# A change to a kernel

A Trainium2 kernel in raw Bass. Each change is traced through the code before it is run; then its result is given, and at the end why.

## The inputs

From the reference program:

~~~python
kernel_name = 'mk_early_fusion_d2_tok_img512_r4_e7622a'
~~~

The reference program's inputs, by name, type and shape:

~~~text
x: float32 [16, 3, 96, 96]
txt: float32 [16, 512, 128]
L0_tok_w: float32 [128, 768]
L0_tok_b: float32 [128]
L0_attn_W1: float32 [128, 640]
L0_attn_b1: float32 [640]
L0_attn_W2: float32 [256, 128]
L0_attn_b2: float32 [128]
L0_attn_gamma: float32 [2, 128]
L0_attn_beta: float32 [2, 128]
L0_attn_norm_scale: float32 []
L0_ffn_W_router: float32 [128, 32]
L0_ffn_b_router: float32 [32]
L0_ffn_W_up: float32 [8, 128, 341]
L0_ffn_b_up: float32 [8, 341]
L0_ffn_W_down: float32 [32, 341, 128]
L0_ffn_b_down: float32 [32, 128]
L1_attn_Wqkv: float32 [384, 128]
L1_attn_gamma: float32 [384]
L1_attn_beta: float32 [384]
L1_attn_Wproj: float32 [128, 128]
L1_attn_bproj: float32 [128]
L1_ffn_ln_scale: float32 [128]
L1_ffn_ln_bias: float32 [128]
L1_ffn_shared_in_w: float32 [512, 128]
L1_ffn_shared_out_w: float32 [128, 256]
L1_ffn_shared_out_b: float32 [128]
L1_ffn_expert_in_w: float32 [512, 128]
L1_ffn_expert_out_weight: float32 [8, 128, 256]
L1_ffn_expert_out_bias: float32 [8, 128]
L1_ffn_group_gate_w: float32 [2, 128]
L1_ffn_expert_gate_w: float32 [8, 128]
L1_ffn_group_bias: float32 [2]
L1_ffn_expert_bias: float32 [8]
~~~

## The kernel

This version passes the check below. Parts that the changes do not touch are left out, as marked.

~~~python
import concourse.bass as bass
from concourse import mybir
from contextlib import ExitStack
import numpy as np
F32 = mybir.dt.float32
BF16 = mybir.dt.bfloat16
I32 = mybir.dt.int32
F32R = mybir.dt.float32r
ALU = mybir.AluOpType
ACT = mybir.ActivationFunctionType
AX = mybir.AxisListType
B = 16
P = 128
TEXT = 512
PATCHES = 36
S = TEXT + PATCHES
NT = B * S
HALF = S // 2
# ... lines 19 to 22 left out
NGRP = 4
SEG = NT // NGRP
SEGP = -(-SEG // 32) * 32
TOPK = NT // NE
BLK = 8
# ... lines 28 to 30 left out
ROUNDS = -(-TOPK // BLK)
# ... lines 32 to 36 left out
HEADS = 8
HD = 16
CT = 3
# ... lines 40 to 42 left out
NTP = TILES * P
NEX = 8
BIAS_ROWS = NE + EXPAND // P
COLS = {}
def _columns():
    at = 0
# ... lines 49 to 63 left out
def layernorm(nc, k, H, XN, variants, tag, gain=None):
    sets = NGRP
    with ExitStack() as st:
        sb = lambda n, s, d: st.enter_context(nc.sbuf_tensor(f"{tag}_{n}", s, d))
        ps = lambda n, s: st.enter_context(nc.psum_tensor(f"{tag}_{n}", s, F32))
# ... lines 69 to 76 left out
        centred, evacuated, squared, var_done, std_done, rstd_done, bc_done, scaled, joined, eps_set = (
# ... lines 78 to 86 left out
        def whole(t, i, g):
            return t[:, bass.ds(((g * NGRP) + i) * S, S)]
# ... lines 89 to 172 left out
        def _(dve):
# ... lines 174 to 178 left out
            with dve.Fori(0, sets) as i:
                for v in range(nv):
# ... lines 181 to 185 left out
                    if gain is not None and v == nv - 1:
                        nc.vector.tensor_scalar(high[:], rstd[v][:], gain, None, ALU.mult).then_inc(rstd_done, 1)
                        dve.wait_ge(rstd_done, n + 2)
                        nc.vector.scalar_tensor_tensor(low[:], rstd[v][:], gain, high[:], ALU.mult, ALU.subtract).then_inc(rstd_done, 1)
                    else:
                        nc.vector.tensor_copy(high[:], rstd[v][:]).then_inc(rstd_done, 1)
                        dve.wait_ge(rstd_done, n + 2)
                        nc.vector.tensor_tensor(low[:], rstd[v][:], high[:], ALU.subtract).then_inc(rstd_done, 1)
                for v in range(nv):
                    for g in range(NGRP):
# ... lines 196 to 199 left out
                        dst = whole(XN, i, g)
                        if v < nv - 1:
                            dst = for_h[g % 2][:]
                            dve.wait_ge(joined, joined0 + 4 * i + g + 1)
                        nc.vector.tensor_tensor(
                            dst.rearrange("p (a b) -> p a b", a=2),
                            whole(base, i, g).rearrange("p (a b) -> p a b", a=2),
# ... lines 207 to 213 stand in the diff
        parts_d = nc.dram_tensor("bias_parts", [3, BIAS_ROWS, P], BF16, kind="Internal").ap()
        bias_rest = st.enter_context(nc.sbuf_tensor("bias_rest", [BIAS_ROWS, P], F32))
        bias_part = [st.enter_context(nc.sbuf_tensor(f"bias_part{n}", [BIAS_ROWS, P], BF16)) for n in range(3)]
        img_in, text_in, const_in, embedded, evacuated, bias_in, cut, laid = (
            sem(n) for n in ("image", "text", "const", "embedded", "evacuated", "bias", "cut", "laid"))
        half = B * PATCHES // 2
        Hb = H[:, 0:NT].rearrange("p (b s) -> p b s", b=B)
        block = st.enter_context(nc.Block())
        consts = [("center", "center"), ("mean32", "mean32"), ("pick_row", "pick_row"), ("cols", "cols"),
                  ("ident", "ident"), ("W1", "W1"), ("W2", "W2"), ("same_expert", "same_expert"),
                  ("earlier_group", "earlier_group"), ("router", "router"), ("group_row", "group_row"), ("lanes", "lanes")]
        @block.sync
        def _(sp):
            sp.dma_start(bias_rest[:], x["bias_rows"]).then_inc(bias_in, 16)
            sp.dma_start(patches[:], x["patches"].rearrange("k p n -> p k n")).then_inc(img_in, 16)
            sp.dma_start(tok_w[:], x["tok_w"].rearrange("k p n -> p k n")).then_inc(img_in, 16)
            sp.dma_start(Hb[:, :, PATCHES:S], x["text"]).then_inc(text_in, 16)
            sp.wait_ge(cut, 6)
            for part in range(3):
                sp.dma_start(parts_d[part], bias_part[part][:]).then_inc(laid, 16)
            sp.wait_ge(laid, 48)
            for part in range(3):
                r = slice(32 * part, 32 * part + 1)
                sp.dma_start(k["down_b3"][r, :], parts_d[part:part + 1, 0:NE, :].rearrange("o e d -> o (e d)")).then_inc(laid, 16)
                sp.dma_start(k["b1_v3"][r, :], parts_d[part:part + 1, NE:BIAS_ROWS, :].rearrange("o e d -> o (e d)")).then_inc(laid, 16)
# ... lines 239 to 242 left out
        def _(act):
# ... lines 244 to 246 left out
            at, _ = COLS["tok_b"]
            for j in range(2):
                act.wait_ge(embedded, j + 1)
                nc.scalar.activation(Hb[:, 8 * j:8 * j + 8, 0:PATCHES],
                                     emb[j][:, 0:half].rearrange("p (b s) -> p b s", b=8),
                                     ACT.Identity, bias=k["cols"][:, at:at + 1]).then_inc(evacuated, 1)
        @block.tensor
        def _(pe):
            pe.wait_ge(img_in, 32)
            for j in range(2):
                for t in range(TOK_K):
                    last = nc.tensor.matmul(emb[j][:, 0:half], tok_w[:, t, :], patches[:, t, j * half:(j + 1) * half],
                                            start=t == 0, stop=t == TOK_K - 1)
                last.then_inc(embedded, 1)
        @block.vector
        def _(dve):
            nc.vector.memset(k["b1_v3"][:], 0.0)
            nc.vector.memset(k["down_b3"][:], 0.0).then_inc(cut, 1)
            dve.wait_ge(bias_in, 16)
            for part in range(3):
                nc.vector.tensor_copy(bias_part[part][:], bias_rest[:]).then_inc(cut, 1)
                dve.wait_ge(cut, 2 * part + 2)
                if part < 2:
                    nc.vector.tensor_tensor(bias_rest[:], bias_rest[:], bias_part[part][:], ALU.subtract).then_inc(cut, 1)
                    dve.wait_ge(cut, 2 * part + 3)
            nc.vector.memset(k["ones_bf"][:], 1.0)
# ... lines 273 to 278 stand in the diff
        ps = lambda n, s: st.enter_context(nc.psum_tensor(f"ga_{n}", s, F32))
        sem = lambda n: st.enter_context(nc.semaphore(f"ga_{n}"))
        cos = sb("cos", [P, 3, S])
        sin = sb("sin", [P, 3, 2, S])
        hs = [[sb(f"hs{p}{part}", [P, S], F32R) for part in range(2)] for p in range(2)]
# ... lines 284 to 297 left out
        zeros_set, filled = sem("zeros_set"), sem("filled")
        ukv = [sb(f"ukv{j}", [P, 2, HALF]) for j in range(2)]
        misc = ps("misc", [P, 2, 512])
        scores = [ps(f"scores{p}", [P, 2, 512]) for p in range(2)]
# ... lines 302 to 306 left out
        met, hs_low, qk_low, w_cut = sem("met"), sem("hs_low"), sem("qk_low"), sem("w_cut")
# ... lines 308 to 310 left out
        def col(name, n=0):
            at, _ = COLS[name]
# ... lines 313 to 315 left out
        def half(t, b, j):
# ... lines 317 to 333 left out
        def _(pe):
# ... lines 335 to 368 left out
            def score(b, p, g, first=False):
                j, mt = divmod(g, 3)
                m0, rows = MTILES[mt]
                if g == 0:
                    pe.wait_ge(qk_low, 2 * b + 2)
                if not first:
                    pe.wait_ge(rot_done, 6 * b + g - 1)
                for side in range(2):
                    m = slice(side * ROPE + m0, side * ROPE + m0 + rows)
                    last = split_matmul(nc, scores[g % 2][0:rows, side, 0:HALF], [part[:, m] for part in key_parts[p]],
                                        [part[:, j * HALF:(j + 1) * HALF] for part in q_parts[p]], True, True)
                last.then_inc(qk_done, 1)
            def weigh(b, p, g, first=False):
                j, mt = divmod(g, 3)
                pe.wait_ge(kern_done, 6 * b + g + 1)
                if mt == 0 and not (first and j == 0):
                    pe.wait_ge(gated, 2 * b + j)
                if g == 0:
                    pe.wait_ge(v_sb, 2 * b + 2)
                for e in range(2):
                    if mt < 2:
                        for side in range(2):
                            last = nc.tensor.matmul(kv[:, e, 0:HALF], v[p][:, mt + 2 * side, e * P:(e + 1) * P],
                                                    kern[g % 2][:, side, :], start=mt == 0 and side == 0, stop=False)
                    else:
                        last = nc.tensor.matmul(kv[:, e, 0:HALF], v[p][0:TAIL2 + tail, 4, e * P:(e + 1) * P],
                                                kern_tail[j][0:TAIL2 + tail, :], start=False, stop=True)
                last.then_inc(kv_done, 1)
            def units(b, p, first=False, final=False):
# ... lines 398 to 609 left out
def moe_first(nc, k, x, H, moe_d):
    rows_d, y_d, slots_d = moe_d
    with ExitStack() as st:
        sb = lambda n, s, d=F32: st.enter_context(nc.sbuf_tensor(n, s, d))
        L = sb("router_logits", [P, SEGP])
        with ExitStack() as lnst:
            XN = lnst.enter_context(nc.sbuf_tensor("XN2", [P, NT], F32))
# ... lines 617 to 622 left out
def token_rows(nc, k, XN, L, rows_d):
    with ExitStack() as st:
        sb = lambda n, s, d=F32: st.enter_context(nc.sbuf_tensor(f"tr_{n}", s, d))
        ps = lambda n, s: st.enter_context(nc.psum_tensor(f"tr_ps_{n}", s, F32))
        sem = lambda n: st.enter_context(nc.semaphore(f"tr_s_{n}"))
# ... lines 628 to 691 left out
        sb = lambda n, s, d=F32: st.enter_context(nc.sbuf_tensor(f"ct_{n}", s, d))
        ps = lambda n, s: st.enter_context(nc.psum_tensor(f"ct_ps_{n}", s, F32))
        sem = lambda n: st.enter_context(nc.semaphore(f"ct_s_{n}"))
        NB32 = SEGP // 32
        T = sb("turned", [P, SEGP])
        PR = sb("probs", [P, SEGP])
        V = sb("order", [P, SEGP])
# ... lines 699 to 710 left out
        top = [sb(f"top{p}", [P, BLK]) for p in range(2)]
# ... lines 712 to 727 left out
         turned, extra, met, id_free) = (sem(n) for n in ("step", "exps", "counted", "summed", "probs_out", "desc_done", "rounds_known",
                                            "id_ready", "id_sent", "lists_in", "lists_f", "turned", "extra", "met", "id_free"))
# ... lines 730 to 804 left out
            nc.vector.tensor_copy(pos[:], k["lanes"][:])
            link(nc.vector.tensor_scalar(dummy[:], k["lanes"][:], group_row[:, 1:2], float(TRASH), ALU.add, ALU.add))
# ... lines 807 to 894 left out
def run_experts(nc, k, x, idx, rows_d, y_d):
    with ExitStack() as st:
        sb = lambda n, s, d=F32: st.enter_context(nc.sbuf_tensor(f"ex_{n}", s, d))
        ps = lambda n, s: st.enter_context(nc.psum_tensor(f"ex_ps_{n}", s, F32))
        sem = lambda n: st.enter_context(nc.semaphore(f"ex_s_{n}"))
# ... lines 900 to 912 left out
        (turned, xt_out, up_done, hid_done, y_done, y_out, met, y_free, ids_kept) = (
            sem(n) for n in ("turned", "xt_out", "up_done", "hid_done", "y_done",
                             "y_out", "met", "y_free", "ids_kept"))
        met_act = sem("met_act")
# ... lines 917 to 1035 left out
def add_rows(nc, k, H, y_d):
    with ExitStack() as st:
        sem = lambda n: st.enter_context(nc.semaphore(f"ar_{n}"))
        NBUF = 4
        rows = [[st.enter_context(nc.sbuf_tensor(f"ar_rows{p}{q}", [P, 5, P], F32)) for q in range(2)] for p in range(NBUF)]
        out_ps = [st.enter_context(nc.psum_tensor(f"ar_ps{p}", [P, 2, 512], F32)) for p in range(NBUF)]
# ... lines 1042 to 1046 left out
        def _(sp):
            sp.sem_inc(turned, NBUF)
            with sp.Fori(0, B // NBUF) as i:
                for p in range(NBUF):
                    c = NBUF * i + p
                    sp.wait_ge(turned, c + 1)
                    for q in range(2):
                        at = c * S
# ... lines 1055 to 1076 left out
        def _(dve):
            with dve.Fori(0, B // NBUF) as i:
                for p in range(NBUF):
                    c = NBUF * i + p
                    dve.wait_ge(turned, NBUF + c + 1)
                    for at, n, bank in ((0, 4 * P, 0), (4 * P, tail, 1)):
                        hb = H[:, bass.ds(c * S + at, n)]
                        last = nc.vector.tensor_tensor(hb, hb, out_ps[p][:, bank, 0:n], ALU.add)
                    last.then_inc(summed, 1)
MAGIC = float(1 << 23)
UPWARD = 1.0 + 2.0 ** -23
def spiking_attention(nc, k, x, H):
    with ExitStack() as st:
        sb = lambda n, s, d=F32: st.enter_context(nc.sbuf_tensor(f"sa_{n}", s, d))
        QKV = sb("qkv", [P, 3, NT])
        scale = sb("scale", [P, 3])
        shift = sb("shift", [P, 3])
        with ExitStack() as lnst:
            XN = lnst.enter_context(nc.sbuf_tensor("XN3", [P, NT], F32))
# ... lines 1096 to 1098 left out
def project_qkv(nc, k, x, XN, QKV, scale, shift):
    with ExitStack() as st:
        sb = lambda n, s, d=F32: st.enter_context(nc.sbuf_tensor(f"pq_{n}", s, d))
        sem = lambda n: st.enter_context(nc.semaphore(f"pq_s_{n}"))
        w = sb("w", [P, 3 * P])
        w3 = sb("w3", [P, 3, 3 * P], BF16)
# ... lines 1105 to 1111 left out
        w_in, cut, clipped, spiked, projected, kept, counted, met, stats_done, std_done = (
            sem(n) for n in ("w_in", "cut", "clipped", "spiked", "projected", "kept", "counted", "met", "stats", "std"))
# ... lines 1114 to 1147 left out
        def _(dve):
# ... lines 1149 to 1155 left out
            def spike(c, p):
                xb = XN[:, bass.ds(c * S, S)]
                nc.vector.tensor_scalar(xb, xb, 4.0, 0.0, ALU.min, ALU.max).then_inc(clipped, 1)
                dve.wait_ge(clipped, c + 1)
                dve.wait_ge(projected, 3 * c - 2)
                dve.sem_inc(met, 1)
                nc.vector.tensor_scalar(xb, xb, UPWARD, MAGIC, ALU.mult, ALU.add).then_inc(spiked, 1)
                dve.wait_ge(spiked, 2 * c + 1)
                nc.vector.tensor_scalar(spikes[p][:], xb, MAGIC, None, ALU.subtract).then_inc(spiked, 1)
# ... lines 1165 to 1181 left out
            with dve.Fori(0, B // NQ - 1) as i:
                for m in range(NQ):
                    spike(NQ * i + m + 1, (m + 1) % 2)
                    count(NQ * i + m, m)
            for m in range(NQ):
                c = B - NQ + m
                if c + 1 < B:
                    spike(c + 1, (m + 1) % 2)
# ... lines 1190 to 1196 left out
            nc.vector.reciprocal(tmp[:], tmp[:]).then_inc(cut, 1)
            dve.wait_ge(cut, 8)
            nc.vector.tensor_tensor(scale[:], tmp[:], k["cols"][:, g0:g0 + 3], ALU.mult).then_inc(cut, 1)
            dve.wait_ge(cut, 9)
            nc.vector.tensor_tensor(tmp[:], mv[:, :, 0], scale[:], ALU.mult).then_inc(cut, 1)
            dve.wait_ge(cut, 10)
            nc.vector.tensor_tensor(shift[:], k["cols"][:, b0:b0 + 3], tmp[:], ALU.subtract).then_inc(cut, 1)
def attend(nc, k, x, H, QKV, scale, shift):
# ... lines 1205 to 1482 stand in the diff
        sb = lambda n, s, d=F32: st.enter_context(nc.sbuf_tensor(f"ff_{n}", s, d))
        F = sb("tokens", [P, NTP])
        layernorm(nc, k, H, F, [(1.0 + 1e-5, 1e-10)], "ln4")
        comb = sb("comb", [P, TILES, NEX])
        cnt = sb("cnt", [P, TILES, NEX + 1])
        shapes = {"expert_in": [P, 4 * P], "shared_in": [P, 4 * P], "expert_out": [P, 2, NEX * P], "shared_out": [P, 2, P],
# ... lines 1489 to 1492 left out
        mix_experts(nc, k, H, F, comb, cnt, high, low, out)
def route_tokens(nc, k, x, F, comb, cnt, high, low):
    with ExitStack() as st:
        sb = lambda n, s, d=F32: st.enter_context(nc.sbuf_tensor(f"rt_{n}", s, d))
        sem = lambda n: st.enter_context(nc.semaphore(f"rt_s_{n}"))
# ... lines 1498 to 1506 left out
        gates_in, scaled, kept, gated, copied, step, shifted, exps, met, loaded, w_high, w_low = (
# ... lines 1508 to 1551 left out
        def _(dve):
# ... lines 1553 to 1562 left out
            at, bt, gt = COLS["ln_scale"][0], COLS["ln_bias"][0], COLS["gate_b"][0]
            nc.vector.tensor_scalar(F[:], F[:], k["cols"][:, at:at + 1], k["cols"][:, bt:bt + 1], ALU.mult, ALU.add).then_inc(scaled, 1)
# ... lines 1565 to 1570 left out
            link(nc.vector.tensor_tensor(GL[:], GL[:], k["cols"][:, gt:gt + 10].unsqueeze(1).broadcast_to([P, TILES, 10]), ALU.add))
# ... lines 1572 to 1609 left out
def mix_experts(nc, k, H, F, comb, cnt, high, low, out):
    with ExitStack() as st:
        sb = lambda n, s, d=F32: st.enter_context(nc.sbuf_tensor(f"mx_{n}", s, d))
        sem = lambda n: st.enter_context(nc.semaphore(f"mx_s_{n}"))
# ... lines 1614 to 1626 left out
        high_done, low_done, f_high, f_low, stored, met = (sem(n) for n in ("high", "low", "f_high", "f_low", "stored", "met"))
# ... lines 1628 to 1632 left out
        def ahead(c):
            return not isinstance(c, int) or c + 2 < CHUNKS
# ... lines 1635 to 1695 left out
            def body(c, p, first, final):
                experts(c, p, 0)
                if not first:
                    finish(c - 1, 1 - p)
                if not final:
                    project(c + 1, 1 - p, "E")
                experts(c, p, 1)
                turn_cnt(c)
                if not final:
                    project(c + 1, 1 - p, "S")
                experts(c, p, 2)
# ... lines 1707 to 1712 left out
        def _(act):
# ... lines 1714 to 1716 left out
            def body(c, p, first, final):
                if not final:
                    swish(c + 1, "E")
                act.wait_ge(cnt_ps, c + 2)
                nc.scalar.activation(cnt_t[:], r_ps[0:NEX + 1, 0:CH], ACT.Copy).then_inc(cnt_out, 1)
                if not final:
                    swish(c + 1, "S")
# ... lines 1724 to 1727 left out
        def _(pool):
# ... lines 1729 to 1737 left out
            def body(c, p, first, final):
                keep(c)
                if not final:
                    hid_low_part(c + 1, 1 - p, "E")
                if ahead(c):
                    f_low_part(c + 2, p)
                if not final:
                    hid_low_part(c + 1, 1 - p, "S")
# ... lines 1746 to 1751 left out
        def _(dve):
# ... lines 1753 to 1763 left out
            def weigh(c, p, t):
                n = 6 * c + 2 * t
                for a in range(2):
                    dve.wait_ge(expert_done, n + a + 1)
                    by = comb[:, bass.ds(CT * c + t, 1), 4 * a:4 * a + 4].rearrange("p o e -> p (o e)").unsqueeze(2).broadcast_to([P, 4, P])
                    nc.vector.tensor_tensor(weighted[:, 4 * a:4 * a + 4, :], e_ps[a][:].rearrange("p (e d) -> p e d", e=4),
                                            by, ALU.mult).then_inc(weighed, 1)
                dve.wait_ge(weighed, n + 4)
                nc.vector.tensor_reduce(R[p][t][:], weighted[:].rearrange("p e d -> p d e"), AX.X, ALU.add).then_inc(reduced, 1)
                dve.wait_ge(reduced, CT * c + t + 1)
# ... lines 1774 to 1779 left out
            def body(c, p, first, final):
                weigh(c, p, 0)
                if not first:
                    add(c - 1)
                if not final:
                    hide(c + 1, 1 - p, "E")
                if ahead(c):
                    f_high_part(c + 2, p)
                weigh(c, p, 1)
                if not final:
                    hide(c + 1, 1 - p, "S")
                weigh(c, p, 2)
# ... lines 1792 to 1799 left out
def build(nc, x, out):
    with ExitStack() as ctx:
        sb = lambda n, s, d=F32: ctx.enter_context(nc.sbuf_tensor(n, s, d))
        H = sb("H", [P, NTP])
        k = {"center": sb("center_sb", [P, P]), "mean32": sb("mean32_sb", [P, 32]), "pick_row": sb("pick_row_sb", [P, P]),
             "pick_row_r": sb("pick_row_r", [P, P], F32R),
             "cols": sb("cols_sb", [P, NCOLS]), "ident": sb("ident_sb", [P, P]), "W1": sb("W1_sb", [P, 5 * P]),
# ... lines 1807 to 1823 left out
def _arrays(inp):
# ... lines 1825 to 1849 left out
    a["cols"] = np.concatenate([parts[n] for n in COLS], axis=1)
# ... lines 1851 to 1863 left out
    a["center"] = (np.eye(P) - 1.0 / P).astype(f)
    a["mean32"] = np.full((P, 32), 1.0 / P, f)
    a["pick_row"] = np.where(np.arange(P)[:, None] % 32 == 0, 1.0, 0.0).astype(f) * np.ones((1, P), f)
    a["ident"] = np.eye(P, dtype=f)
    lane = np.arange(P)
    a["same_expert"] = (lane[:, None] % NE == lane[None] % NE).astype(f)
    a["earlier_group"] = ((lane[:, None] % NE == lane[None] % NE) & (lane[:, None] // NE < lane[None] // NE)).astype(f)
# ... lines 1871 to 1877 stand in the diff
    ct, stt = np.zeros((P, 3, S), f), np.zeros((P, 3, 2, S), f)
    for t, (m0, rows) in enumerate(MTILES):
        ct[:rows, t] = cos[m0:m0 + rows]
        stt[:rows, t, 0] = sin[m0:m0 + rows]
        stt[:rows, t, 1] = -sin[m0:m0 + rows]
# ... lines 1883 to 1894 left out
~~~

## The check

Each version is built for the chip and then run in the instruction-level simulator with its race detector on. The run must end, and the outputs must be finite and agree with the reference within bounds. A version can fail by a data race, a semaphore race, a deadlock, NaN or inf, wrong values, a read of memory that it has not written, or a refusal by the build. The simulator fills memory that was never written with NaN and refuses most reads of bytes that still belong to an earlier tile. The race detector takes semaphore waits and drains, with what follows from them, as order. Queue order serves between TensorE's matmuls and transposes, except in the row-tile case below; on another engine it does not order a compute instruction's write after an earlier compute instruction's read, whatever the distance. It also counts as data races, when nothing orders them, two engines on one PSUM bank and 32-partition quadrant, reads included; two matmuls from different row tiles of one tiling mode into one bank and quadrant; and two Pool instructions in which different Q7 cores both read or both write the same 16 partitions, the cores being counted from each operand's start partition. A wait on an engine's compute instruction covers its earlier compute instructions. Most reads of SBUF or PSUM bytes last written under another tensor's name are refused, padding included.

## Change 1, to the kernel above

~~~diff
--- before.py
+++ after.py
@@ -207,7 +207,7 @@
                             bc_ps[n][:, :, 0:HALF], ALU.mult).then_inc(scaled, 1)
 def load_inputs(nc, x, k, H):
     with ExitStack() as st:
-        sem = lambda n: st.enter_context(nc.semaphore(f"in_{n}"))
+        sem = lambda n: nc.alloc_semaphore(f"in_{n}")
         patches = st.enter_context(nc.sbuf_tensor("patches", [P, TOK_K, B * PATCHES], F32))
         tok_w = st.enter_context(nc.sbuf_tensor("tok_w_sb", [P, TOK_K, P], F32))
         emb = [st.enter_context(nc.psum_tensor(f"embedding{j}", [P, 512], F32)) for j in range(2)]
@@ -273,6 +273,7 @@
             nc.vector.memset(H[:, NT:NTP], 0.0)
             dve.wait_ge(const_in, 16 * len(consts))
             nc.vector.tensor_copy(k["pick_row_r"][:], k["pick_row"][:])
+    nc.clear_and_free_semaphores([img_in, text_in, const_in, embedded, evacuated, bias_in, cut, laid])
 def gated_attention(nc, k, x, H, HN, moe_d):
     with ExitStack() as st:
         sb = lambda n, s, d=F32: st.enter_context(nc.sbuf_tensor(f"ga_{n}", s, d))
@@ -1205,278 +1206,309 @@
     with ExitStack() as st:
         sb = lambda n, s, d=F32: st.enter_context(nc.sbuf_tensor(f"at_{n}", s, d))
         sem = lambda n: st.enter_context(nc.semaphore(f"at_s_{n}"))
-        relu = [sb(f"relu{n}", [P, S]) for n in range(3)]
+        QA = 256
+        QR = S - 2 * QA
+        KT = 5
+        STEPS = 2 * KT + 1
+        TAIL = S - 4 * P
+        raw_q, raw_k, raw_v = (sb(f"raw_{n}", [P, S]) for n in "qkv")
+        raw2 = sb("raw2", [P, 2, S])
+        raw_d = sb("raw_d", [P, S])
+        raw2_d = sb("raw2_d", [P, 2, S])
         vs = sb("vs", [P, S], BF16)
-        qs = sb("qs", [P, S], BF16)
-        ks = [sb(f"ks{p}", [P, S], BF16) for p in range(2)]
-        qm = [sb(f"qm{p}", [P, HEADS, S], BF16) for p in range(2)]
-        ve = [sb(f"ve{p}", [P, 5, 4, 32], BF16) for p in range(2)]
-        vo = [sb(f"vo{p}", [P, 5, 4, 32], BF16) for p in range(2)]
-        clip = [[sb(f"clip{p}{u}", [P, 2, HALF], BF16) for u in range(4)] for p in range(2)]
-        fours = sb("fours", [P, HALF], BF16)
+        vsum = [sb(f"vsum{m}", [P, 1]) for m in range(3)]
+        ks = [sb(f"ks{m}", [P, S], BF16) for m in range(3)]
+        qm = [sb(f"qm{m}", [P, 2, S], BF16) for m in range(3)]
+        vv = [sb(f"vv{m}", [P, KT, 2, 4, 32], BF16) for m in range(3)]
+        clip = [[sb(f"clip{n}{half}", [P, 2, 2 * QA], BF16) for half in range(2)] for n in range(3)]
         ident = sb("ident", [P, P], BF16)
-        out_r = [sb(f"out_r{j}", [P, HALF]) for j in range(2)]
-        out_s = [sb(f"out_s{j}", [P, HALF], BF16) for j in range(2)]
+        out_r = [sb(f"out_r{j}", [P, QA + j * QR]) for j in range(2)]
+        out_s = [sb(f"out_s{j}", [P, QA + j * QR], BF16) for j in range(2)]
         w = sb("w", [P, P])
         w3 = sb("w3", [P, 3, P], BF16)
-        headmask = sb("headmask", [P, HEADS])
+        parity = sb("parity", [P, 2])
         four = sb("four", [P, 1])
+        up_scale = sb("up_scale", [P, 3])
+        up_shift = sb("up_shift", [P, 3])
         slot = [st.enter_context(nc.psum_tensor(f"at_slot{n}", [P, 2, 512], F32)) for n in range(3)]
         out_ps = [st.enter_context(nc.psum_tensor(f"at_out{j}", [P, 512], F32)) for j in range(2)]
-        (w_in, cut, relu_done, steps, spiked, masked, s_ps, by_dve, by_act, o_done, vt_ps, ve_done, vo_done, out_relu,
-         out_spiked, proj_ps, resid, met, ready) = (sem(n) for n in (
-            "w_in", "cut", "relu", "steps", "spiked", "masked", "scores", "by_dve", "by_act", "o_done", "vt", "ve", "vo",
-            "out_relu", "out_spiked", "proj", "resid", "met", "ready"))
-        met_pe = sem("met_pe")
-        TAIL = S - 4 * P
-        PAIRS = [(0, 2), (1, 3), (4, 6), (5, 7)]
-        SLOT = [[0, 1, 2, 0], [1, 2, 0, 1]]
-        V, Q, K = range(3)
-        WHERE = [2, 0, 1]
+        (w_in, cut, steps, d_steps, q_ready, k_ready, v_ready, sum_ready, s_ps, by_dve, by_act, o_done, vt_ps, v_pos, v_neg, out_relu,
+         out_spiked, proj_ps, resid, ready, met, met_act, met_pe) = (sem(n) for n in (
+            "w_in", "cut", "steps", "d_steps", "q_ready", "k_ready", "v_ready", "sum_ready", "scores", "by_dve", "by_act", "o_done", "vt", "v_pos",
+            "v_neg", "out_relu", "out_spiked", "proj", "resid", "ready", "met", "met_act", "met_pe"))
+        Q, K, V = range(3)
         rows_of = lambda t: P if t < 4 else TAIL
-        vt_view = out_ps[0][:, 0:5 * P // 2].bitcast(BF16).rearrange("p (t h d) -> p t h d", t=5, d=32)
+        width = lambda j: QA + j * QR
+        vt_view = out_ps[0][:, 0:KT * P // 2].bitcast(BF16).rearrange("p (t g d) -> p t g d", t=KT, g=4)
         block = st.enter_context(nc.Block())
+        def ahead(b, m, T, by):
+            return (b, m, T + by) if T + by < STEPS else (b + 1, (m + 1) % 3, T + by - STEPS)
+        def batches(eng, body):
+            body(0, 0, True, False)
+            with eng.Fori(0, 4) as i:
+                for m in range(3):
+                    body(3 * i + m + 1, (m + 1) % 3, False, False)
+            for b in range(B - 3, B):
+                body(b, b % 3, False, b == B - 1)
         @block.sync
         def _(sp):
             sp.dma_start(w[:], x["wproj"]).then_inc(w_in, 16)
-            sp.dma_start(headmask[:], x["headmask"]).then_inc(w_in, 16)
+            sp.dma_start(parity[:], x["parity"]).then_inc(w_in, 16)
         @block.tensor
         def _(pe):
-            def score(b, p, T, units, first=False):
-                j, t = divmod(T, 5)
-                TT = 10 * b + T
-                if T == 0 and units[0] == 0:
-                    pe.wait_ge(masked, b + 1)
-                    pe.wait_ge(spiked, 3 * b + 3)
-                for u in units:
-                    heads = PAIRS[u]
-                    if T % 2 == 0:
-                        last_use = [(by_dve, 2 * TT), (by_act, 2 * TT), (by_act, 2 * TT - 1), (by_dve, 2 * TT + 1)][u]
+            def score(b, m, T, half, first=False):
+                n = STEPS * b + T
+                if half == 0 and T == 0:
+                    pe.wait_ge(q_ready, b + 1)
+                    pe.wait_ge(k_ready, b + 1)
+                if not first:
+                    if half == 0:
+                        pe.wait_ge(by_act, n - 1)
                     else:
-                        last_use = [(by_act, 2 * TT - 1), (by_dve, 2 * TT), (by_act, 2 * TT), (by_dve, 2 * TT + 1)][u]
-                    if not (first and u < 3):
-                        pe.wait_ge(*last_use)
-                    for s, h in enumerate(heads):
-                        last = nc.tensor.matmul(slot[SLOT[T % 2][u]][0:rows_of(t), s, 0:HALF], ks[p][:, t * P:t * P + rows_of(t)],
-                                                qm[p][:, h, j * HALF:(j + 1) * HALF], start=True, stop=True)
-                    last.then_inc(s_ps, 1)
-            def weigh(b, p, T):
-                j, t = divmod(T, 5)
-                TT = 10 * b + T
-                r = rows_of(t)
-                pe.wait_ge(by_dve, 2 * TT + 2)
+                        pe.wait_ge(by_dve, n)
+                to = slot[(m + 2 * T + half) % 3]
+                pe.sem_inc(met_pe, 1)
+                for g in (2 * half, 2 * half + 1):
+                    lanes = slice(32 * g, 32 * g + 32)
+                    if T < 2 * KT:
+                        j, t = divmod(T, KT)
+                        last = nc.tensor.matmul(to[0:rows_of(t), g % 2, :].rearrange("p (s n) -> p s n", s=2), ks[m][lanes, t * P:t * P + rows_of(t)],
+                                                qm[m][lanes, :, j * QA:(j + 1) * QA], start=True, stop=True)
+                    else:
+                        for t in range(KT):
+                            last = nc.tensor.matmul(to[0:rows_of(t), g % 2, 2 * QR * t:2 * QR * (t + 1)].rearrange("p (s n) -> p s n", s=2),
+                                                    ks[m][lanes, t * P:t * P + rows_of(t)], qm[m][lanes, :, 2 * QA:S], start=True, stop=True)
+                last.then_inc(s_ps, 1)
+            def weigh(b, m, T):
+                n = STEPS * b + T
                 if T == 0:
-                    pe.wait_ge(ve_done, b + 1)
-                    pe.wait_ge(vo_done, b + 1)
-                if T == 5:
+                    pe.wait_ge(v_neg, b + 1)
+                if T == KT:
                     pe.wait_ge(resid, 2 * b)
+                pe.wait_ge(by_dve, n + 1)
+                pe.wait_ge(by_act, n + 1)
                 pe.sem_inc(met_pe, 1)
-                for h in range(0, HEADS, 2):
-                    u, s = (0 if h < 4 else 2), h // 2 % 2
-                    nc.tensor.matmul(out_ps[j][16 * h:16 * h + 32, 0:HALF], ve[p][0:r, t, h // 2, :], clip[T % 2][u][0:r, s, :],
-                                     start=t == 0, stop=False)
-                nc.tensor.matmul(out_ps[j][:, 0:HALF], vo[p][0:r, t].rearrange("p h d -> p (h d)"), fours[0:r, :],
-                                 start=False, stop=False)
-                pe.wait_ge(by_act, 2 * TT + 2)
-                pe.sem_inc(met_pe, 1)
-                for h in range(1, HEADS, 2):
-                    u, s = (1 if h < 4 else 3), h // 2 % 2
-                    last = nc.tensor.matmul(out_ps[j][16 * h - 16:16 * h + 16, 0:HALF], vo[p][0:r, t, h // 2, :],
-                                            clip[T % 2][u][0:r, s, :], start=False, stop=t == 4)
+                for t in [T % KT] if T < 2 * KT else range(KT):
+                    r = rows_of(t)
+                    for e in range(2):
+                        for g in range(4):
+                            if T < 2 * KT:
+                                to = out_ps[T // KT][32 * g:32 * g + 32, 0:QA]
+                                of = clip[(2 * m + T) % 3][g // 2][0:r, g % 2, e * QA:(e + 1) * QA]
+                            else:
+                                to = out_ps[1][32 * g:32 * g + 32, QA:QA + QR]
+                                of = clip[(2 * m + T) % 3][g // 2][0:r, g % 2, 2 * QR * t + e * QR:2 * QR * t + (e + 1) * QR]
+                            last = nc.tensor.matmul(to, vv[m][0:r, t, e, g, :], of, start=T in (0, KT) and e == 0,
+                                                    stop=e == 1 and (T == KT - 1 or (T == 2 * KT and t == KT - 1)), skip_group_check=True)
                 last.then_inc(o_done, 1)
             def project(b, j):
-                pe.wait_ge(out_spiked, 2 * b + j + 2)
+                pe.wait_ge(out_spiked, 2 * b + j + 1)
                 for part in range(3):
-                    last = nc.tensor.matmul(out_ps[j][:, 0:HALF], w3[:, part, :], out_s[j][:], start=part == 0, stop=part == 2)
+                    last = nc.tensor.matmul(out_ps[j][:, 0:width(j)], w3[:, part, :], out_s[j][:], start=part == 0, stop=part == 2)
                 last.then_inc(proj_ps, 1)
             def turn_values(b, first=False):
-                pe.wait_ge(spiked, 3 * b + 1)
+                pe.wait_ge(v_ready, b + 1)
                 if not first:
                     pe.wait_ge(resid, 2 * b - 1)
-                flat = out_ps[0][:, 0:5 * P // 2].bitcast(BF16)
-                for t in range(5):
+                flat = out_ps[0][:, 0:KT * P // 2].bitcast(BF16)
+                for t in range(KT):
                     last = nc.tensor.transpose(flat[0:rows_of(t), t * P:(t + 1) * P], vs[:, t * P:t * P + rows_of(t)], ident[:])
                 last.then_inc(vt_ps, 1)
-            def steps_of(b, p, first=False, final=False):
-                for T in range(10):
-                    ahead = (b, p, T + 1) if T < 9 else (b + 1, 1 - p, 0)
-                    if T < 9 or not final:
-                        score(*ahead, range(3))
+            def steps_of(b, m, first, final):
+                for T in range(STEPS):
+                    if T + 1 < STEPS or not final:
+                        score(*ahead(b, m, T, 1), 1)
+                    if T + 2 < STEPS or not final:
+                        score(*ahead(b, m, T, 2), 0)
+                    weigh(b, m, T)
                     if T == 2 and not first:
                         project(b - 1, 1)
-                    weigh(b, p, T)
-                    if T < 9 or not final:
-                        score(*ahead, range(3, 4))
                     if T == 7:
                         project(b, 0)
-                    if T == 8 and not final:
+                    if T == 9 and not final:
                         turn_values(b + 1)
-            pe.sem_inc(proj_ps, 1)
             pe.wait_ge(ready, 2)
             turn_values(0, True)
-            score(0, 0, 0, range(4), True)
-            steps_of(0, 0, first=True)
-            with pe.Fori(0, (B - 2) // 2) as i:
-                steps_of(2 * i + 1, 1)
-                steps_of(2 * i + 2, 0)
-            steps_of(B - 1, 1, final=True)
+            score(0, 0, 0, 0, True)
+            score(0, 0, 0, 1, True)
+            score(0, 0, 1, 0, True)
+            batches(pe, steps_of)
             project(B - 1, 1)
         @block.scalar
         def _(act):
-            def rectify(b, n, first=False):
-                if not first:
-                    act.wait_ge(spiked, 3 * b + n - 2)
-                    act.sem_inc(met, 1)
-                c = WHERE[n]
-                nc.scalar.activation(relu[n][:], QKV[:, c, bass.ds(b * S, S)], ACT.Relu, bias=shift[:, c:c + 1],
-                                     scale=scale[:, c:c + 1]).then_inc(relu_done, 1)
-            def clip_odd(b, T, first=False):
-                TT = 10 * b + T
-                r = rows_of(T % 5)
-                for u in (1, 3):
-                    act.wait_ge(s_ps, 4 * TT + u + 1)
-                    if not first:
-                        act.wait_ge(o_done, TT - 1)
-                    nc.scalar.activation(clip[T % 2][u][0:r], slot[SLOT[T % 2][u]][0:r, :, 0:HALF], ACT.Relu,
-                                         bias=four[0:r], scale=-1.0).then_inc(by_act, 1)
-            def out_rectify(b, j):
-                act.wait_ge(o_done, 10 * b + 5 * j + 5)
+            def clip_high(b, m, T, first=False):
+                n = STEPS * b + T
+                act.wait_ge(s_ps, 2 * n + 2)
+                if not (first and T < 3):
+                    act.wait_ge(o_done, n - 2)
+                of, to = slot[(m + 2 * T + 1) % 3], clip[(2 * m + T) % 3][1]
+                act.sem_inc(met_act, 1)
+                if T < 2 * KT:
+                    r = rows_of(T % KT)
+                    nc.scalar.activation(to[0:r], of[0:r], ACT.Relu, bias=four[0:r], scale=-1.0).then_inc(by_act, 1)
+                else:
+                    nc.scalar.activation(to[:, :, 0:2 * QR * KT], of[:, :, 0:2 * QR * KT], ACT.Relu, bias=four[:], scale=-1.0).then_inc(by_act, 1)
+            def negative_values(b, m):
+                act.wait_ge(v_pos, b + 1)
+                for e in range(2):
+                    last = nc.scalar.activation(vv[m][:, :, e, 2:4, HD * e:HD * e + HD], vt_view[:, :, 2:4, HD * e:HD * e + HD], ACT.Copy, scale=-1.0)
+                last.then_inc(v_neg, 1)
+            def out_rectify(b, m, j):
+                act.wait_ge(o_done, STEPS * b + (KT if j == 0 else STEPS))
+                act.wait_ge(sum_ready, b + 1)
                 if not (isinstance(b, int) and b == 0):
-                    act.wait_ge(out_spiked, 2 * b + j)
-                nc.scalar.activation(out_r[j][:], out_ps[j][:, 0:HALF], ACT.Relu, scale=float(HD) ** -0.5).then_inc(out_relu, 1)
-            def odd_values(b, p):
-                act.wait_ge(ve_done, b + 1)
-                for t0, t1, r in ((0, 4, P), (4, 5, TAIL)):
-                    last = nc.scalar.activation(vo[p][0:r, t0:t1, :, HD:32], vt_view[0:r, t0:t1, :, HD:32], ACT.Copy, scale=-1.0)
-                last.then_inc(vo_done, 1)
-            def steps_of(b, p, first=False, final=False):
-                for T in range(10):
-                    if T < 9:
-                        clip_odd(b, T + 1, first and T == 0)
-                    elif not final:
-                        clip_odd(b + 1, 0)
-                    if T == 0 and not first:
-                        out_rectify(b - 1, 1)
-                    if T < 3 and not final:
-                        rectify(b + 1, T)
-                    if T == 5:
-                        out_rectify(b, 0)
-                    if T == 9 and not final:
-                        odd_values(b + 1, 1 - p)
+                    act.wait_ge(out_spiked, 2 * b + j - 1)
+                act.sem_inc(met_act, 1)
+                nc.scalar.activation(out_r[j][:], out_ps[j][:, 0:width(j)], ACT.Relu, bias=vsum[m][:], scale=float(HD) ** -0.5).then_inc(out_relu, 1)
+            def steps_of(b, m, first, final):
+                for T in range(STEPS):
+                    clip_high(b, m, T, first)
+                    if T == 1 and not first:
+                        out_rectify(b - 1, (m + 2) % 3, 1)
+                    if T == 6:
+                        out_rectify(b, m, 0)
+                    if T == STEPS - 1 and not final:
+                        negative_values(b + 1, (m + 1) % 3)
             act.wait_ge(ready, 1)
-            for n in range(3):
-                rectify(0, n, True)
-            odd_values(0, 0)
-            clip_odd(0, 0, True)
-            steps_of(0, 0, first=True)
-            with act.Fori(0, (B - 2) // 2) as i:
-                steps_of(2 * i + 1, 1)
-                steps_of(2 * i + 2, 0)
-            steps_of(B - 1, 1, final=True)
-            out_rectify(B - 1, 1)
+            negative_values(0, 0)
+            batches(act, steps_of)
+            out_rectify(B - 1, (B - 1) % 3, 1)
+        def affine(eng, dst, b, c):
+            return eng.tensor_scalar(dst, QKV[:, c, bass.ds(b * S, S)], up_scale[:, c:c + 1], up_shift[:, c:c + 1], ALU.mult, ALU.add)
+        def bound(eng, dst, of, top):
+            return eng.tensor_scalar(dst, of, 0.0, top, ALU.max, ALU.min)
+        def whole(eng, dst, of):
+            return eng.tensor_scalar(dst, of, MAGIC, MAGIC, ALU.add, ALU.subtract)
         @block.gpsimd
         def _(pool):
-            def mask(b, p, first=False):
-                pool.wait_ge(spiked, 3 * b + 2)
+            PER = 11
+            def step(ins, at):
+                ins.then_inc(steps, 1)
+                pool.wait_ge(steps, at + 1)
+            def queries(b, m, at):
+                pool.wait_ge(q_ready, b)
+                step(affine(nc.gpsimd, raw_q[:], b, Q), at)
+                bound(nc.gpsimd, raw2[:, 0, :], raw_q[:], parity[:, 0:1]).then_inc(steps, 1)
+                step(bound(nc.gpsimd, raw2[:, 1, :], raw_q[:], parity[:, 1:2]), at + 2)
+                if b > 2:
+                    pool.wait_ge(s_ps, 2 * STEPS * (b - 2))
+                whole(nc.gpsimd, qm[m][:], raw2[:]).then_inc(q_ready, 1)
+            def keys_begin(b, at):
+                pool.wait_ge(k_ready, b)
+                step(affine(nc.gpsimd, raw_k[:], b, K), at)
+                step(bound(nc.gpsimd, raw_k[:], raw_k[:], 4.0), at + 1)
+            def keys_end(b, m):
+                if b > 2:
+                    pool.wait_ge(s_ps, 2 * STEPS * (b - 2))
+                whole(nc.gpsimd, ks[m][:], raw_k[:]).then_inc(k_ready, 1)
+            def values(b, at):
+                if b > 0:
+                    pool.wait_ge(v_ready, b)
+                step(affine(nc.gpsimd, raw_v[:], b, V), at)
+                step(bound(nc.gpsimd, raw_v[:], raw_v[:], 4.0), at + 1)
+                if b > 0:
+                    pool.wait_ge(vt_ps, b)
+                    pool.wait_ge(sum_ready, b)
+                whole(nc.gpsimd, vs[:], raw_v[:]).then_inc(v_ready, 1)
+            def out_spike(b, j, at):
+                pool.wait_ge(out_relu, 2 * b + j + 1)
+                nc.gpsimd.tensor_scalar(out_r[j][:], out_r[j][:], 4.0, UPWARD, ALU.min, ALU.mult).then_inc(steps, 1)
+                pool.wait_ge(steps, at + 1)
+                if b > 0:
+                    pool.wait_ge(proj_ps, 2 * b + j - 1)
+                whole(nc.gpsimd, out_s[j][:], out_r[j][:]).then_inc(out_spiked, 1)
+            def steps_of(b, m, first, final):
+                nxt = (m + 1) % 3
+                at = 2 if first else 9 * b + 1
+                if not final:
+                    queries(b + 1, nxt, at)
                 if not first:
-                    pool.wait_ge(s_ps, 40 * b - 40)
-                pool.sem_inc(met, 1)
-                for h in range(HEADS):
-                    last = nc.gpsimd.tensor_scalar(qm[p][:, h, :], qs[:], headmask[:, h:h + 1], 1.0, ALU.mult, ALU.mult)
-                last.then_inc(masked, 1)
+                    out_spike(b - 1, 1, at + (0 if final else 3))
+                if not final:
+                    values(b + 1, at + 4 - first)
+                    keys_begin(b + 1, at + 6 - first)
+                out_spike(b, 0, at + (1 if final else 8 - first))
+                if not final:
+                    keys_end(b + 1, nxt)
             pool.wait_ge(w_in, 32)
-            mask(0, 0, True)
-            mask(1, 1, True)
-            with pool.Fori(0, (B - 2) // 2) as i:
-                mask(2 * i + 2, 0)
-                mask(2 * i + 3, 1)
+            pool.wait_ge(ready, 1)
+            values(0, 0)
+            for b in range(B):
+                steps_of(b, b % 3, b == 0, b == B - 1)
+            out_spike(B - 1, 1, 9 * (B - 1) + 1 + 2)
         @block.vector
         def _(dve):
-            def clip_even(b, T, first=False):
-                TT = 10 * b + T
-                r = rows_of(T % 5)
-                for u in (0, 2):
-                    dve.wait_ge(s_ps, 4 * TT + u + 1)
-                    if not first:
-                        dve.wait_ge(o_done, TT - 1)
-                    nc.vector.tensor_scalar(clip[T % 2][u][0:r], slot[SLOT[T % 2][u]][0:r, :, 0:HALF], 4.0, None,
-                                            ALU.min).then_inc(by_dve, 1)
-            def spike(dst, r, n, done):
+            def clip_low(b, m, T, first=False):
+                n = STEPS * b + T
+                dve.wait_ge(s_ps, 2 * n + 1)
+                if not (first and T < 3):
+                    dve.wait_ge(o_done, n - 2)
+                of, to = slot[(m + 2 * T) % 3], clip[(2 * m + T) % 3][0]
                 dve.sem_inc(met, 1)
-                nc.vector.tensor_scalar(r, r, 4.0, UPWARD, ALU.min, ALU.mult).then_inc(steps, 1)
-                dve.wait_ge(steps, n + 1)
+                if T < 2 * KT:
+                    r = rows_of(T % KT)
+                    nc.vector.tensor_scalar(to[0:r], of[0:r], 4.0, None, ALU.min).then_inc(by_dve, 1)
+                else:
+                    nc.vector.tensor_scalar(to[:, :, 0:2 * QR * KT], of[:, :, 0:2 * QR * KT], 4.0, None, ALU.min).then_inc(by_dve, 1)
+            def positive_values(b, m):
+                dve.wait_ge(vt_ps, b + 1)
+                for e in range(2):
+                    last = nc.vector.tensor_copy(vv[m][:, :, e, 0:2, HD * e:HD * e + HD], vt_view[:, :, 0:2, HD * e:HD * e + HD])
+                last.then_inc(v_pos, 1)
+            def sum_values(b, m):
+                dve.wait_ge(v_ready, b + 1)
+                if not (isinstance(b, int) and b < 3):
+                    dve.wait_ge(out_relu, 2 * b - 3)
                 dve.sem_inc(met, 1)
-                nc.vector.tensor_scalar(dst, r, MAGIC, MAGIC, ALU.add, ALU.subtract).then_inc(done, 1)
-            def spikes_of(b, p, n, order, first=False):
-                dve.wait_ge(relu_done, 3 * b + n + 1)
-                if not first:
-                    if n == V:
-                        dve.wait_ge(vt_ps, b)
-                    elif n == Q:
-                        dve.wait_ge(masked, b)
-                    else:
-                        dve.wait_ge(s_ps, 40 * b - 40)
-                spike((vs, qs, ks[p])[n][:], relu[n][:], order, spiked)
-            def out_spikes(b, j, order):
-                dve.wait_ge(out_relu, 2 * b + j + 1)
-                if not (isinstance(b, int) and b == 0):
-                    dve.wait_ge(proj_ps, 2 * b + j)
-                spike(out_s[j][:], out_r[j][:], order, out_spiked)
+                nc.vector.tensor_reduce(vsum[m][64:P, :], vs[64:P, :], AX.X, ALU.add).then_inc(sum_ready, 1)
             def residual(b, j):
-                dve.wait_ge(proj_ps, 2 * b + j + 2)
-                hb = H[:, bass.ds(b * S + j * HALF, HALF)]
+                dve.wait_ge(proj_ps, 2 * b + j + 1)
+                hb = H[:, bass.ds(b * S + j * QA, width(j))]
                 at, _ = COLS["proj_b"]
                 dve.sem_inc(met, 1)
-                nc.vector.scalar_tensor_tensor(hb, out_ps[j][:, 0:HALF], k["cols"][:, at:at + 1], hb, ALU.add, ALU.add).then_inc(resid, 1)
-            def even_values(b, p):
-                dve.wait_ge(vt_ps, b + 1)
-                for t0, t1, r in ((0, 4, P), (4, 5, TAIL)):
-                    last = nc.vector.tensor_copy(ve[p][0:r, t0:t1, :, 0:HD], vt_view[0:r, t0:t1, :, 0:HD])
-                last.then_inc(ve_done, 1)
-            def steps_of(b, p, first=False, final=False):
-                for T in range(10):
-                    if T < 9:
-                        clip_even(b, T + 1, first and T == 0)
-                    elif not final:
-                        clip_even(b + 1, 0)
-                    n = 5 * b + 2
-                    if T == 1 and not first:
-                        out_spikes(b - 1, 1, n)
-                    if T in (2, 4, 5) and not final:
-                        at = (2, 4, 5).index(T)
-                        spikes_of(b + 1, 1 - p, at, n + 1 + at, first)
-                    if T == 3 and not first:
+                nc.vector.scalar_tensor_tensor(hb, out_ps[j][:, 0:width(j)], k["cols"][:, at:at + 1], hb, ALU.add, ALU.add).then_inc(resid, 1)
+            def steps_of(b, m, first, final):
+                for T in range(STEPS):
+                    clip_low(b, m, T, first)
+                    if T == 4 and not first:
                         residual(b - 1, 1)
-                    if T == 6:
-                        out_spikes(b, 0, n + 1 if final else n + 4)
-                    if T == 8:
+                    if T == 9:
                         residual(b, 0)
-                    if T == 9 and not final:
-                        even_values(b + 1, 1 - p)
-            nc.vector.memset(four[:], 4.0).then_inc(ready, 1)
-            nc.vector.memset(fours[:], -4.0)
-            for p in range(2):
-                nc.vector.memset(ve[p][:], 0.0)
-                nc.vector.memset(vo[p][:], 0.0)
+                    if T == STEPS - 1 and not final:
+                        positive_values(b + 1, (m + 1) % 3)
+                        sum_values(b + 1, (m + 1) % 3)
+            nc.vector.memset(four[:], 4.0)
+            for m in range(3):
+                nc.vector.memset(vv[m][:], 0.0)
+                nc.vector.memset(vsum[m][:], 0.0)
+                nc.vector.memset(slot[m][:], 0.0)
+            for j in range(2):
+                nc.vector.memset(out_ps[j][:], 0.0)
+            nc.vector.tensor_scalar(up_scale[:], scale[:], UPWARD, None, ALU.mult)
+            nc.vector.tensor_scalar(up_shift[:], shift[:], UPWARD, None, ALU.mult).then_inc(ready, 1)
             nc.vector.tensor_copy(ident[:], k["ident"][:])
             dve.wait_ge(w_in, 32)
+            dve.wait_ge(ready, 1)
+            affine(nc.vector, raw_d[:], 0, Q).then_inc(d_steps, 1)
+            dve.wait_ge(d_steps, 1)
+            for e in range(2):
+                bound(nc.vector, raw2_d[:, e, :], raw_d[:], parity[:, e:e + 1]).then_inc(d_steps, 1)
+            dve.wait_ge(d_steps, 3)
+            whole(nc.vector, qm[0][:], raw2_d[:]).then_inc(q_ready, 1)
+            affine(nc.vector, raw_d[:], 0, K).then_inc(d_steps, 1)
+            dve.wait_ge(d_steps, 4)
+            bound(nc.vector, raw_d[:], raw_d[:], 4.0).then_inc(d_steps, 1)
+            dve.wait_ge(d_steps, 5)
+            whole(nc.vector, ks[0][:], raw_d[:]).then_inc(k_ready, 1)
             for part in range(3):
                 nc.vector.tensor_copy(w3[:, part, :], w[:]).then_inc(cut, 1)
                 dve.wait_ge(cut, 2 * part + 1)
                 nc.vector.tensor_tensor(w[:], w[:], w3[:, part, :], ALU.subtract).then_inc(cut, 1)
                 dve.wait_ge(cut, 2 * part + 2)
             dve.sem_inc(ready, 1)
-            dve.sem_inc(out_spiked, 1)
-            for n in range(3):
-                spikes_of(0, 0, n, n, True)
-            even_values(0, 0)
-            clip_even(0, 0, True)
-            steps_of(0, 0, first=True)
-            with dve.Fori(0, (B - 2) // 2) as i:
-                steps_of(2 * i + 1, 1)
-                steps_of(2 * i + 2, 0)
-            steps_of(B - 1, 1, final=True)
-            out_spikes(B - 1, 1, 5 * (B - 1) + 4)
+            positive_values(0, 0)
+            sum_values(0, 0)
+            batches(dve, steps_of)
             residual(B - 1, 1)
 def last_ffn(nc, k, x, H, out):
     with ExitStack() as st:
@@ -1871,7 +1903,7 @@
     a["group_row"] = np.stack([lane // NE * SEG, lane // NE * BLK, lane % NE * BLOCKS, lane % 2 * 0], 1).astype(f)
     a["lanes"] = np.broadcast_to(np.arange(BLK, dtype=f), (P, BLK))
     a["empty_slots"] = (TRASH + BLK * NGRP + np.arange(NE * SLOTS) % SLOTS).reshape(-1, BLK).astype(np.int32)
-    a["headmask"] = (lane[:, None] // HD == np.arange(HEADS)[None]).astype(f)
+    a["parity"] = 4.0 * (lane[:, None] // HD % 2 == np.arange(2)[None]).astype(f)
     inv_freq = (10000.0 ** (-np.arange(ROPE) / ROPE)).astype(f)
     angle = (np.arange(S, dtype=f)[None] * inv_freq[:, None]).astype(f).astype(np.float64)
     cos, sin = (fn(angle) / 128 for fn in (np.cos, np.sin))
~~~

### Trace

1. Hunks.
- `load_inputs`: eight semaphores come from `nc.alloc_semaphore`, and `clear_and_free_semaphores` follows the `with`.
- `attend`: new SBUF `raw_*`, `vsum`, `ks`/`qm`/`vv`/`clip` three deep, `parity`, `up_scale`, `up_shift`. PSUM stays `slot[0..2]` (2 banks each) and `out_ps[0..1]`. QA=256, QR=548-512=36, STEPS=11, TAIL=36.
- PE: score matmuls on 32-partition `lanes`, weigh with `skip_group_check`. ACT: `clip_high`, `negative_values`, `out_rectify`. Pool: spiking of q, k, v and outputs. DVE: `clip_low`, `sum_values`, spiking of q and k of batch 0 in a prologue.
- `_arrays`: `headmask` becomes `parity`.

2. Semaphore clear. The call stands after the `ExitStack` closes, hence after the `Block` exits. Whether the block exit orders every engine and DMA before the clear lies in the builder; the Trainium skill does not say, and no finding rests on it.

3. Score banks. Do two row tiles share a bank? `g` in `(2*half, 2*half+1)` uses lanes 32g and bank `g % 2` of slot `(m+2T+half)%3`: two row tiles, two banks, 2×256=512 columns each. Since 22 mod 3 = 1 and m=b%3, the slot is (2n+half)%3 with n=11b+T. Unit u=2n+half reuses the slot of u-3. Half 0 at n: the previous user is half 1 of n-2, read by ACT, and `by_act >= n-1` covers it. Half 1 at n: the previous user is half 0 of n-1, read by DVE, and `by_dve >= n` covers it. Those readers waited on `s_ps`, so the earlier matmuls from another row tile are complete. At T=10 the five matmuls per g share a row tile and write 72×5=360 columns.

4. PE issue order. Prologue: u=0,1,2. Trip T=0: (T+1, half 1) is u=3, (T+2, half 0) is u=4. `s_ps` reaches u+1 in order, matching `clip_low` (2n+1) and `clip_high` (2n+2). Final batch: T=9 issues (10,1), T=10 none. The counts agree.

5. Clip buffers. `(2m+T)%3` equals n%3 since 11 mod 3 = 2. The writer at n waits `o_done >= n-2`, the weigh of n-3. The T=10 clips read all 128 partitions; rows 36..127 hold zeros from the `memset(slot[m])` or earlier scores, so the bytes are written. The memsets precede the `ready` increment on DVE, and PE waits `ready >= 2`.

6. `ready`. The first increment is on `tensor_scalar(up_shift...)`, the second is `dve.sem_inc(ready, 1)` after `dve.wait_ge(ready, 1)`. Waits for 1 and 2 each have one meeting increment.

7. DVE prologue on `raw_d`, line by line.
- `affine(nc.vector, raw_d[:], 0, Q)` writes, `d_steps`=1, waited.
- Two `bound(nc.vector, raw2_d[:, e, :], raw_d[:], ...)` read `raw_d`, `d_steps`=2,3.
- `dve.wait_ge(d_steps, 3)`, then `whole(qm[0], raw2_d)`.
- `affine(nc.vector, raw_d[:], 0, K)` overwrites `raw_d`. Is the write after those reads ordered? The wait for 3 covers both bounds and stands before it. Closed.
- Waits 4 and 5 order the in-place bound and `whole(ks[0], raw_d)`.

8. `q_ready`/`k_ready` take a DVE increment for batch 0 and Pool increments later. `queries(1)` opens with `pool.wait_ge(q_ready, 1)`, `keys_begin(1)` with `wait_ge(k_ready, 1)`, so Pool's increments follow DVE's. The same waits order the rewrite of `raw2` and `raw_k` after the earlier `whole`.

9. Pool `steps` count. `values(0,0)`: 1,2. First batch, at=2: queries give 3,4,5 (waits 3, 5); values at 5: 6,7; keys at 7: 8,9; `out_spike` at 9: 10. b=1: at=10; queries 11-13, out_spike at 13 → 14, values at 14 → 15,16, keys 17,18, out_spike at 18 → 19 = at for b=2. Final: at=136, spikes 137, 138, last at 138 → 139. All agree.

10. Pool neighbours. The two `bound(nc.gpsimd, raw2[:, e, :], raw_q[:], parity[:, e:e+1])` have no wait between them. Both read `raw_q` and `parity` from partition 0, so each core reads its own 16 partitions both times; the outputs are disjoint columns from partition 0. The cross-core rule is not met. `keys_end(b+1)` followed by `queries(b+2)`: all operands start at partition 0. Pool touches no PSUM.

11. Pool rewrites. `qm[m]`, `ks[m]` wait `s_ps >= 22(b-2)`, the last score of batch b-3. `vs` waits `vt_ps >= b` and `sum_ready >= b`. `out_s[j]` waits `proj_ps >= 2b+j-1`, the projection (b-1,j), number 2(b-1)+j+1. ACT's write of `out_r[j]` waits `out_spiked >= 2b+j-1`, the same index. Order of `out_relu`, `out_spiked`, `proj_ps`, `resid` is (0,0),(0,1),(1,0) on each engine.

12. `out_ps[0]`. Transposes of b+1 wait `resid >= 2b+1`, residual (b,0). DVE reads `vt_view` after `vt_ps`, ACT after `v_pos`, so the two readers are serial. `weigh(b,0)` waits `v_neg >= b+1`. `out_rectify(b,0)` waits `o_done >= 11b+5`. The projection follows through `out_spiked`. The tail tile's rows 36..127 are read from memset bytes of the same tensor, which are zeros; weigh reads only `vv[m][0:r, t]`. For b=0, ACT waits `ready >= 1`.

13. `out_ps[1]`. `weigh(b,5)` waits `resid >= 2b`, residual (b-1,1). At T=10 columns 256..291 get `start=False`. The Trainium skill, PSUM, states that a first matmul clears the written bits over the whole bank for the quadrants written; T=5, e=0 does so for each g, so the first T=10 write overwrites and later ones add. Each quadrant holds one clear per group. Rows r=36 and r=128 both start at partition 0.

14. `vv[m]` rewrite for b+1: its readers are the weighs of batch b-2, complete before `vt_ps >= b+2` on PE. `vsum[m]`: `sum_values(b)` waits `out_relu >= 2b-3`, number of (b-2,0); the last reader is (b-3,1), number 2b-4. In `Fori`, b+1 runs from 2: wait 2·2-3=1, reachable. Covered.

15. Deadlock. Pool for batch b: `queries(b+1)`, then `out_spike(b-1,1)` needs ACT T=1 of b, needing scores (b,1) only. PE prefetches (b+1,0,0) at T=9, needing `k_ready >= b+2`; `keys_end` follows `out_spike(b,0)`, fed by ACT at T=6. `values(b+1)` needs `sum_ready >= b+1` from DVE T=10 of b-1. DVE residual at T=4 needs the projection at PE T=2, after weigh 2; T=9 needs PE T=7. `clip_high` at T=10 precedes `negative_values`, needing `v_pos` after PE T=9. No cycle.

16. Values. Heads in g=2,3 use relu(4-s) against -v, giving Σ v·min(s,4) - 4Σv. Scale 16^-0.5=0.25 turns the missing term into Σv, which is `vsum[64:P]` as bias; partitions 0..63 keep 0. `parity` bounds the other head to 0 and the own head to 4. UPWARD is now folded into scale and shift separately; fp32 rounding differs by an ulp, which matters only at near-ties of the rounding, a small risk.

17. Weighing. No certain fault appears. Possible ones: the ordering of the semaphore clear, spike flips at ties, and SBUF growth that cannot be summed (`qm` shrinks, raw buffers grow). The riskiest new access is the row-tiled score matmul into a reused slot bank, closed by `pe.wait_ge(by_act, n - 1)` and `pe.wait_ge(by_dve, n)`. A pass is expected.

Verdict before the run: it passes the check (chance of passing: 62 in 100).

### Result

The version passed the check. It also gave the right result on a Trainium2 chip.

## Why change 1 passed

A near version failed with a data race:

~~~text
RaceCondition: Single-core race (core 0)
WRITE(at_raw) without proper synchronization with prior op READ(at_raw) which is Pool instruction #594, but this WRITE is only synchronized with Pool instructions through #593.
Prior Instruction I-9305 :  PL TensorScalarPtr out=[dt.bfloat16@at_vs_set:[[548, 128], [1, 548]]] in=[dt.float32@at_raw_set:[[548, 128], [1, 548]], 8388608, 8388608] op0=AluOpType.add reverse0=False op1=AluOpType.subtract reverse1=False apply_transpose=False is_tensor_scalar_addr=False is_scalar_tensor_tensor=False is_tensor_tensor_scan=False negate_second_output=False  update:S[at_s_v_ready]++1
[cut]
~~~

From that version to this one (the hunks that bear on the fault; 5 others are left out):

~~~diff
--- before.py
+++ after.py
@@ -1211,5 +1212,5 @@
         STEPS = 2 * KT + 1
         TAIL = S - 4 * P
-        raw = sb("raw", [P, S])
+        raw_q, raw_k, raw_v = (sb(f"raw_{n}", [P, S]) for n in "qkv")
         raw2 = sb("raw2", [P, 2, S])
         raw_d = sb("raw_d", [P, S])
@@ -1387,33 +1387,33 @@
                 pool.wait_ge(steps, at + 1)
             def queries(b, m, at):
-                step(affine(nc.gpsimd, raw[:], b, Q), at)
-                bound(nc.gpsimd, raw2[:, 0, :], raw[:], parity[:, 0:1]).then_inc(steps, 1)
-                step(bound(nc.gpsimd, raw2[:, 1, :], raw[:], parity[:, 1:2]), at + 2)
-                if not (isinstance(b, int) and b < 3):
-                    pool.wait_ge(s_ps, 2 * STEPS * (b - 2) + 1)
-                pool.sem_inc(met_pool, 1)
+                pool.wait_ge(q_ready, b)
+                step(affine(nc.gpsimd, raw_q[:], b, Q), at)
+                bound(nc.gpsimd, raw2[:, 0, :], raw_q[:], parity[:, 0:1]).then_inc(steps, 1)
+                step(bound(nc.gpsimd, raw2[:, 1, :], raw_q[:], parity[:, 1:2]), at + 2)
+                if b > 2:
+                    pool.wait_ge(s_ps, 2 * STEPS * (b - 2))
                 whole(nc.gpsimd, qm[m][:], raw2[:]).then_inc(q_ready, 1)
             def keys_begin(b, at):
-                step(affine(nc.gpsimd, raw[:], b, K), at)
-                step(bound(nc.gpsimd, raw[:], raw[:], 4.0), at + 1)
+                pool.wait_ge(k_ready, b)
+                step(affine(nc.gpsimd, raw_k[:], b, K), at)
+                step(bound(nc.gpsimd, raw_k[:], raw_k[:], 4.0), at + 1)
             def keys_end(b, m):
-                if not (isinstance(b, int) and b < 3):
-                    pool.wait_ge(s_ps, 2 * STEPS * (b - 2) + 1)
-                pool.sem_inc(met_pool, 1)
-                whole(nc.gpsimd, ks[m][:], raw[:]).then_inc(k_ready, 1)
-            def values(b, m, at):
-                step(affine(nc.gpsimd, raw[:], b, V), at)
-                step(bound(nc.gpsimd, raw[:], raw[:], 4.0), at + 1)
-                if not (isinstance(b, int) and b == 0):
+                if b > 2:
+                    pool.wait_ge(s_ps, 2 * STEPS * (b - 2))
+                whole(nc.gpsimd, ks[m][:], raw_k[:]).then_inc(k_ready, 1)
+            def values(b, at):
+                if b > 0:
+                    pool.wait_ge(v_ready, b)
+                step(affine(nc.gpsimd, raw_v[:], b, V), at)
+                step(bound(nc.gpsimd, raw_v[:], raw_v[:], 4.0), at + 1)
+                if b > 0:
                     pool.wait_ge(vt_ps, b)
                     pool.wait_ge(sum_ready, b)
-                pool.sem_inc(met_pool, 1)
-                whole(nc.gpsimd, vs[:], raw[:]).then_inc(v_ready, 1)
+                whole(nc.gpsimd, vs[:], raw_v[:]).then_inc(v_ready, 1)
             def out_spike(b, j, at):
                 pool.wait_ge(out_relu, 2 * b + j + 1)
-                pool.sem_inc(met_pool, 1)
                 nc.gpsimd.tensor_scalar(out_r[j][:], out_r[j][:], 4.0, UPWARD, ALU.min, ALU.mult).then_inc(steps, 1)
                 pool.wait_ge(steps, at + 1)
-                if not (isinstance(b, int) and b == 0):
+                if b > 0:
                     pool.wait_ge(proj_ps, 2 * b + j - 1)
                 whole(nc.gpsimd, out_s[j][:], out_r[j][:]).then_inc(out_spiked, 1)
@@ -1426,5 +1426,5 @@
                     out_spike(b - 1, 1, at + (0 if final else 3))
                 if not final:
-                    values(b + 1, nxt, at + 4 - first)
+                    values(b + 1, at + 4 - first)
                     keys_begin(b + 1, at + 6 - first)
                 out_spike(b, 0, at + (1 if final else 8 - first))
@@ -1433,8 +1433,7 @@
             pool.wait_ge(w_in, 32)
             pool.wait_ge(ready, 1)
-            values(0, 0, 0)
-            pool.wait_ge(q_ready, 1)
-            pool.wait_ge(k_ready, 1)
-            batches(pool, steps_of)
+            values(0, 0)
+            for b in range(B):
+                steps_of(b, b % 3, b == 0, b == B - 1)
             out_spike(B - 1, 1, 9 * (B - 1) + 1 + 2)
         @block.vector
~~~

The weakest place is Pool's reuse of its staging buffers. The rule comes from the check's description: outside TensorE, queue order does not order a compute instruction's write after an earlier compute instruction's read.

The near version staged q, k and v in one `raw`. The message names the read: Pool instruction #594, output `at_vs`, input `at_raw`, incrementing `v_ready`, which is `whole(nc.gpsimd, vs[:], raw[:]).then_inc(v_ready, 1)`. The write is not printed. It is synchronized only through #593, so by the diff it is the next `affine` into `raw`, since every later write follows a `steps` wait that covers #594: in `queries` after the prologue's `values(0, 0, 0)`, or in `keys_begin` after a later `values`. Between them stood no wait on `v_ready`; the `steps` waits reach only the `bound` before the `whole`.

This version splits the buffer into `raw_q`, `raw_k` and `raw_v`, so the following `affine` writes other bytes. Each buffer's next rewrite has its own wait. `values(b, at)` opens with `pool.wait_ge(v_ready, b)`, met by the `whole` of batch b-1 that read `raw_v`. `pool.wait_ge(k_ready, b)` does the same for `raw_k`. `pool.wait_ge(q_ready, b)` covers the `whole` reading `raw2` and, as a later Pool instruction, the two `bound` reads of `raw_q`. No run with the split buffers but without these three waits is shown.

The trace in hindsight. The forecast was right. Step 8 closed the write-after-read on `raw2` and `raw_k` through the `q_ready` and `k_ready` waits. No step checked `raw_v` and `pool.wait_ge(v_ready, b)`, the counterpart of the near version's fault; step 17 ranked the score banks riskiest instead.

Step 15 is wrong in "needing scores (b,1) only": `out_rectify(b - 1, ..., 1)` also waits `o_done >= 11b`, `sum_ready >= b` and, for b > 1, `out_spiked >= 2b-2`. Work of batches before b meets these waits, so its finding of no cycle stands.

Steps 2 and 17 rested on builder behaviour and left-out lines. The result settles the semaphore clear, SBUF space and rounding ties for these inputs.

To carry over. When a change reuses a Pool or DVE staging buffer across stages, find for every buffer the last instruction on each engine that reads it and check that the next write comes after a wait that covers each of those readers, for example on its own increment or on that of a later compute instruction of its engine, or, for a reader on the writer's own engine, after an explicit drain of that engine; queue order alone does not satisfy the check.
